# Final Chebyshev step, layer-norm feed and fp8 matmul tail regrouped by column chunks, with the first layer-norm row work moved earlier on Pool

A Trainium2 kernel in raw Bass, reviewed for correctness before it was run.

## The reference

~~~python
import numpy as np
import jax
import jax.numpy as jnp
def _softmax(x, axis=-1):
    return jax.nn.softmax(x, axis=axis)
def _gelu(x):
    return jax.nn.gelu(x, approximate=True)
def _silu(x):
    return jax.nn.silu(x)
def _sigmoid(x):
    return jax.nn.sigmoid(x)
def _layernorm(x, axis=-1, eps=1e-05):
    m = jnp.mean(x, axis=axis, keepdims=True)
    v = jnp.var(x, axis=axis, keepdims=True)
    return (x - m) / jnp.sqrt(v + eps)
def _scatter_add(tgt, idx, src, axis=0):
    return tgt.at[idx].add(src)
def _segment_sum(src, seg, n):
    return jax.ops.segment_sum(src, seg, n)
kernel_name = 'mk_gnn_ffn_d2_gnn_r8_407905'
def setup_inputs(seed: int=0):
    np.random.seed(seed)
    _w = jnp.asarray
    def _rec_inputs():
        import jax
        import jax.numpy as jnp
        _gk = jax.random.key(seed)
        x = -0.0002928 + 1 * jax.random.normal(jax.random.fold_in(_gk, 1), (1024, 512), jnp.float32)
        src = jax.random.randint(jax.random.fold_in(_gk, 2), (32768,), 0, 1024, jnp.int32)
        dst = jax.random.randint(jax.random.fold_in(_gk, 3), (32768,), 0, 1024, jnp.int32)
        _o = jnp.argsort(dst, stable=True)
        src = src[_o]
        dst = dst[_o]
        return (x, src, dst)
    x, src, dst = _rec_inputs()
    def _L0_gnn_setup():
        import jax, jax.numpy as jnp
        import numpy as np
        N_NODES = 1024
        N_EDGES = 32768
        D_IN = 512
        D_OUT = 512
        key = jax.random.key(seed)
        k1, k2, k3 = jax.random.split(key, 3)
        x = jax.random.normal(k1, (N_NODES, D_IN), dtype=jnp.float32)
        edge_index = jax.random.randint(k2, (2, N_EDGES), 0, N_NODES, dtype=jnp.int64)
        weight = jax.random.normal(k3, (D_IN, D_OUT), dtype=jnp.float32)
        bias = jnp.zeros((D_OUT,), dtype=jnp.float32)
        return {'x': x, 'edge_index': edge_index, 'weight': weight, 'bias': bias}
    _L0_gnn_all = _L0_gnn_setup()
    _L0_gnn_in = {k: v for k, v in _L0_gnn_all.items() if k in ('weight', 'bias')}
    del _L0_gnn_all
    def _L0_ffn_setup():
        import jax, jax.numpy as jnp
        import numpy as np
        S, B, D, F, E, K = (1024, 2, 512, 256, 8, 2)
        key = jax.random.key(seed)
        ks = jax.random.split(key, 12)
        s = lambda *sh: 1.0 / np.sqrt(sh[0])
        inp = {'x': jax.random.normal(ks[0], (S, B, D), dtype=jnp.float32), 'Wg': jax.random.normal(ks[1], (D, E), dtype=jnp.float32) * s(D), 'bg': jnp.zeros((E,), dtype=jnp.float32), 'W1': jax.random.normal(ks[2], (E, D, F), dtype=jnp.float32) * s(D), 'b1': jnp.zeros((E, F), dtype=jnp.float32), 'W2': jax.random.normal(ks[3], (E, F, D), dtype=jnp.float32) * s(F), 'b2': jnp.zeros((E, D), dtype=jnp.float32), 'Ws1': jax.random.normal(ks[4], (D, F), dtype=jnp.float32) * s(D), 'bs1': jnp.zeros((F,), dtype=jnp.float32), 'Ws2': jax.random.normal(ks[5], (F, D), dtype=jnp.float32) * s(F), 'bs2': jnp.zeros((D,), dtype=jnp.float32)}
        return inp
    _L0_ffn_all = _L0_ffn_setup()
    _L0_ffn_in = {k: v for k, v in _L0_ffn_all.items() if k in ('Wg', 'bg', 'W1', 'b1', 'W2', 'b2', 'Ws1', 'bs1', 'Ws2', 'bs2')}
    del _L0_ffn_all
    def _L1_gnn_setup():
        import jax, jax.numpy as jnp
        import numpy as np
        N_NODES = 2500
        N_EDGES = 18750
        IN_C = 512
        OUT_C = 512
        K_INIT = 7
        def _spmm(row, col, lap, x, num_nodes):
            msgs = lap[:, None] * x[col]
            return jax.ops.segment_sum(msgs, row, num_segments=num_nodes)
        key = jax.random.key(seed)
        k1, k2, k3, k4 = jax.random.split(key, 4)
        x = jax.random.normal(k1, (N_NODES, IN_C), dtype=jnp.float32)
        edge_index = jax.random.randint(k2, (2, N_EDGES), 0, N_NODES, dtype=jnp.int32)
        bound = 1.0 / np.sqrt(IN_C * (K_INIT + 1))
        weight = jax.random.uniform(k3, (K_INIT + 1, IN_C, OUT_C), dtype=jnp.float32, minval=-bound, maxval=bound)
        bias = jax.random.uniform(k4, (OUT_C,), dtype=jnp.float32, minval=-bound, maxval=bound)
        return {'x': x, 'edge_index': edge_index, 'weight': weight, 'bias': bias}
    _L1_gnn_all = _L1_gnn_setup()
    _L1_gnn_in = {k: v for k, v in _L1_gnn_all.items() if k in ('weight', 'bias')}
    del _L1_gnn_all
    def _L1_ffn_setup():
        import jax, jax.numpy as jnp
        import numpy as np
        FP8_MAX = 448.0
        K, N = (512, 512)
        key = jax.random.key(seed)
        kx, kw = jax.random.split(key)
        x = jax.random.normal(kx, (8, 1024, K), dtype=jnp.float32)
        weight = jax.random.normal(kw, (K, N), dtype=jnp.float32) * 0.02
        return {'x': x, 'weight': weight}
    _L1_ffn_all = _L1_ffn_setup()
    _L1_ffn_in = {k: v for k, v in _L1_ffn_all.items() if k in ('weight',)}
    del _L1_ffn_all
    return {'x': x, 'src': src, 'dst': dst, 'L0_gnn_weight': _L0_gnn_in['weight'], 'L0_gnn_bias': _L0_gnn_in['bias'], 'L0_ffn_Wg': _L0_ffn_in['Wg'], 'L0_ffn_bg': _L0_ffn_in['bg'], 'L0_ffn_W1': _L0_ffn_in['W1'], 'L0_ffn_b1': _L0_ffn_in['b1'], 'L0_ffn_W2': _L0_ffn_in['W2'], 'L0_ffn_b2': _L0_ffn_in['b2'], 'L0_ffn_Ws1': _L0_ffn_in['Ws1'], 'L0_ffn_bs1': _L0_ffn_in['bs1'], 'L0_ffn_Ws2': _L0_ffn_in['Ws2'], 'L0_ffn_bs2': _L0_ffn_in['bs2'], 'L1_gnn_weight': _L1_gnn_in['weight'], 'L1_gnn_bias': _L1_gnn_in['bias'], 'L1_ffn_weight': _L1_ffn_in['weight']}
def reference(x, src, dst, L0_gnn_weight, L0_gnn_bias, L0_ffn_Wg, L0_ffn_bg, L0_ffn_W1, L0_ffn_b1, L0_ffn_W2, L0_ffn_b2, L0_ffn_Ws1, L0_ffn_bs1, L0_ffn_Ws2, L0_ffn_bs2, L1_gnn_weight, L1_gnn_bias, L1_ffn_weight):
    import jax
    import jax.numpy as jnp
    def _L0_gnn_ref(x, edge_index, weight, bias):
        import jax, jax.numpy as jnp
        import numpy as np
        N_NODES = 1024
        N_EDGES = 32768
        D_IN = 512
        D_OUT = 512
        n = x.shape[0]
        adj = jnp.zeros((n, n), dtype=x.dtype)
        adj = adj.at[edge_index[0], edge_index[1]].set(1.0)
        adj = adj.at[edge_index[1], edge_index[0]].set(1.0)
        adj = adj + jnp.eye(n, dtype=x.dtype)
        deg = jnp.sum(adj, axis=1)
        dinv = 1.0 / jnp.sqrt(deg)
        adj = adj * dinv[:, None] * dinv[None, :]
        return adj @ (x @ weight) + bias
    def _L0_ffn_ref(x, Wg, bg, W1, b1, W2, b2, Ws1, bs1, Ws2, bs2):
        import jax, jax.numpy as jnp
        import numpy as np
        S, B, D, F, E, K = (1024, 2, 512, 256, 8, 2)
        gate_logits = jnp.einsum('sbd,de->sbe', x, Wg) + bg
        weights, selected = jax.lax.top_k(gate_logits, K)
        weights = jax.nn.softmax(weights.astype(jnp.float32), axis=-1)
        onehot = jax.nn.one_hot(selected, E, dtype=weights.dtype)
        comb = jnp.einsum('sbk,sbke->sbe', weights, onehot)
        h = jax.nn.relu(jnp.einsum('sbd,edf->sbef', x, W1) + b1)
        y = jnp.einsum('sbef,efd->sbed', h, W2) + b2
        out = jnp.einsum('sbe,sbed->sbd', comb, y)
        hs = jax.nn.relu(jnp.einsum('sbd,df->sbf', x, Ws1) + bs1)
        shared = jnp.einsum('sbf,fd->sbd', hs, Ws2) + bs2
        out = out + 1.0 / K * shared
        return out
    def _L1_gnn_ref(x, edge_index, weight, bias):
        import jax, jax.numpy as jnp
        import numpy as np
        N_NODES = 2500
        N_EDGES = 18750
        IN_C = 512
        OUT_C = 512
        K_INIT = 7
        def _spmm(row, col, lap, x, num_nodes):
            msgs = lap[:, None] * x[col]
            return jax.ops.segment_sum(msgs, row, num_segments=num_nodes)
        row, col = (edge_index[0], edge_index[1])
        num_nodes = x.shape[0]
        Kw = weight.shape[0]
        deg = jax.ops.segment_sum(jnp.ones_like(row, dtype=x.dtype), row, num_segments=num_nodes)
        dinv = jnp.where(deg > 0, jax.lax.rsqrt(jnp.maximum(deg, 1e-30)), 0.0)
        lap = -dinv[row] * dinv[col]
        Tx_0 = x
        out = Tx_0 @ weight[0]
        Tx_1 = _spmm(row, col, lap, x, num_nodes)
        out = out + Tx_1 @ weight[1]
        for k in range(2, Kw):
            Tx_2 = 2.0 * _spmm(row, col, lap, Tx_1, num_nodes) - Tx_0
            out = out + Tx_2 @ weight[k]
            Tx_0, Tx_1 = (Tx_1, Tx_2)
        return out + bias
    def _L1_ffn_ref(x, weight):
        import jax, jax.numpy as jnp
        import numpy as np
        FP8_MAX = 448.0
        K, N = (512, 512)
        B, S, _ = x.shape
        x2d = x.reshape(-1, K)
        x_amax = jnp.max(jnp.abs(x2d))
        x_scale = FP8_MAX / jnp.maximum(x_amax, 1e-12)
        x_fp8 = jnp.clip(x2d * x_scale, -FP8_MAX, FP8_MAX).astype(jnp.float8_e4m3fn)
        w_amax = jnp.max(jnp.abs(weight))
        w_scale = FP8_MAX / jnp.maximum(w_amax, 1e-12)
        w_fp8 = jnp.clip(weight.T * w_scale, -FP8_MAX, FP8_MAX).astype(jnp.float8_e4m3fn)
        res = jnp.matmul(x_fp8.astype(jnp.float32), w_fp8.astype(jnp.float32).T)
        out = res * (1.0 / x_scale * (1.0 / w_scale))
        return out.reshape(B, S, N).astype(x.dtype)
    edge_index = jnp.stack([src, dst])
    x = x + _L0_gnn_ref(_layernorm(x, axis=-1), edge_index, L0_gnn_weight, L0_gnn_bias)
    x = x + _L0_ffn_ref(_layernorm(x, axis=-1)[None], L0_ffn_Wg, L0_ffn_bg, L0_ffn_W1, L0_ffn_b1, L0_ffn_W2, L0_ffn_b2, L0_ffn_Ws1, L0_ffn_bs1, L0_ffn_Ws2, L0_ffn_bs2)[0]
    x = x + _L1_gnn_ref(_layernorm(x, axis=-1), edge_index, L1_gnn_weight, L1_gnn_bias)
    x = x + _L1_ffn_ref(_layernorm(x, axis=-1)[None], L1_ffn_weight)[0]
    return x
_drawn_inputs = setup_inputs
def setup_inputs(seed=0):
    import zlib
    import numpy as np
    out = dict(_drawn_inputs(seed))
    spreads = {'L0_gnn_bias': (0.0, 0.1),
     'L0_ffn_bg': (0.0, 0.1),
     'L0_ffn_b1': (0.0, 0.463),
     'L0_ffn_b2': (0.0, 0.321),
     'L0_ffn_bs1': (0.0, 0.676),
     'L0_ffn_bs2': (0.0, 0.468)}
    factors = {'L1_gnn_bias': 8.0}
    for name, (base, spread) in spreads.items():
        noise = np.random.default_rng([zlib.crc32(name.encode()), seed]).standard_normal(out[name].shape)
        drawn = base * np.exp(spread * noise) if base else spread * noise
        out[name] = jnp.asarray(drawn.astype(out[name].dtype))
    for name, factor in factors.items():
        out[name] = (out[name] * factor).astype(out[name].dtype)
    return out
~~~

## The kernel before

This version passed the check below.

Parts that the change does not touch are left out, as marked.

~~~python
from contextlib import ExitStack
import concourse.bass as bass
from concourse import mybir
F32 = mybir.dt.float32
F32R = mybir.dt.float32r
BF16 = mybir.dt.bfloat16
I32 = mybir.dt.int32
U32 = mybir.dt.uint32
ALU = mybir.AluOpType
ACT = mybir.ActivationFunctionType
AX_X = mybir.AxisListType.X
ABSMAX = bass.bass_isa.ReduceOp.absmax
MAX = bass.bass_isa.ReduceOp.max
P = 128
N = 1024
D = 512
NB = N // P
KD = D // P
E = 32768
PAIRS = E // (2 * P)
TILES = E // P
WD = 16
NW = N // WD
SH = P // WD
SL = N // SH
WG = 512 // SL
NG = NW // WG
TPW = TILES // NW
BEFORE = 3
VIS = TPW + 2 * BEFORE
CHUNK = TPW * WG
ACT_COLS = 6
ACT_FROM = 3
RING = 4
NE = 9
F = 256
FB = F // P
KC = 8
EPS = 1e-5
FP8_MAX = 448.0
EXACT = 4096
HALVES = N // 512
CK = 64 + NE
KB = 1024
MAGIC = 1.5 * 2.0 ** 20
GCN_BANKS = (0, 1, 4, 5)
BT_BANKS = (2, 3, 6, 7)
def build(nc, x_in, src_in, dst_in, w0_in, bias0_in, wg_in, bg_in, w1_in, b1_in, w2_in, b2_in,
          wc_in, bias1_in, wf_in, out):
    ctx = ExitStack()
    with ctx:
# ... lines 52 to 54 left out
        def sem(name):
            return ctx.enter_context(nc.semaphore(name))
        AT = at("AT", [P, NB, N], F32R, 0)
# ... lines 58 to 60 left out
        U = 80
# ... lines 62 to 82 left out
        S = at("S", [P, NB, N], F32R, U + 0)
        B = at("B", [P, NB, N], BF16, U + 32)
# ... lines 85 to 129 left out
        tab = at("tab", [1, 2 * NW + 1], I32, U + 75)
        w_hi = [[at(f"w{k + 1}_hi{i}", [P, KD, F] if k == 0 else [P, FB, D], F32R, U + (32, 16)[i] + 4 * k)
                 for k in range(2)] for i in range(2)]
        w_lo = [[at(f"w{k + 1}_lo{i}", [P, KD, F] if k == 0 else [P, FB, D], F32R, U + (32, 16)[i] + 8 + 4 * k)
                 for k in range(2)] for i in range(2)]
        w_raw = [[at(f"w{k + 1}_raw{i}", [P, KD, F] if k == 0 else [P, FB, D], F32, U + 96 + 8 * i + 4 * k)
                  for k in range(2)] for i in range(2)]
        h_hi = [at(f"h_hi{i}", [P, FB, N], F32R, U + 48 + 16 * i) for i in range(2)]
# ... lines 138 to 147 left out
        pair = at("pair", [P, 5, NB], F32, U + 91.5)
        comb2 = at("comb2", [P, NB, NE], F32, U + 91.6875)
        gate_rows = at("gate_rows", [16, N], F32, U + 92)
        comb_parts = at("comb_parts", [P, NB, CK], F32R, U + 0)
        b2_raw = at("b2_raw", [P, D], F32, U + 4)
        wc_hi = [at(f"wc_hi{i}", [P, KD, D], F32R, U + (0, 96)[i]) for i in range(2)]
        wc_lo = [at(f"wc_lo{i}", [P, KD, D], F32R, U + (8, 104)[i]) for i in range(2)]
        wc_raw = at("wc_raw", [P, KD, D], F32, U + 112)
        b = [at(f"b{i}", [P, NB, D], F32, U + 32 - 16 * i) for i in range(2)]
        c_hi = [at("c_hi0", [P, NB, D], F32R, U + 48), at("c_hi1", [P, NB, D], F32R, 64)]
        c_lo = [at("c_lo0", [P, NB, D], F32R, U + 64), at("c_lo1", [P, NB, D], F32R, U + 80)]
        xr = at("xr", [P, NB, D], F32, 64)
        bias1 = at("bias1", [P, D], F32, U + 80)
        deg_row = at("deg_row", [1, N], F32, U + 92)
        xhT = at("xhT", [P, KD, N], F32, U + 32)
        xq = at("xq", [P, KD, N], BF16, U + 84)
        wq = at("wq", [P, KD, D], BF16, U + 0)
        qtmp_w = [[at(f"qtmp_w{c}{n}", [P, 1, D], F32, U + 4 + 6 * c + 2 * n) for n in range(3)] for c in range(2)]
        qtmp_x = [[at(f"qtmp_x{c}{n}", [P, 2, 512], F32, U + (4, 48)[c] + 4 * n) for n in range(3)] for c in range(2)]
        scaled_out = at("scaled_out", [P, 4, D], F32, U + 60)
        bank = [ctx.enter_context(nc.psum_tensor(f"bank{i}", [P, 512], F32)) for i in range(8)]
        x_spill = nc.dram_tensor("x_spill", [P, NB, D], F32, kind="Internal").ap()
        edges_in = sem("edges_in")
        x_ld = [sem(f"x_ld{m}") for m in range(NB)]
        w0_ld = sem("w0_ld")
        small_ld = sem("small_ld")
        bias0_ld = sem("bias0_ld")
        consts = sem("consts")
        w0_split = sem("w0_split")
        wg_split = sem("wg_split")
        wg_hi_done = sem("wg_hi_done")
        idx_rows = sem("idx_rows")
        idx_turned = sem("idx_turned")
        idx_kept = sem("idx_kept")
        off_ready = sem("off_ready")
        off_row = sem("off_row")
        path_ready = sem("path_ready")
# ... lines 185 to 245 left out
        big_ready = sem("big_ready")
        deg1_done = sem("deg1_done")
        deg1_kept = sem("deg1_kept")
        deg1_pow = sem("deg1_pow")
        dinv1_ready = sem("dinv1_ready")
        b_zero = sem("b_zero")
        wc_ld = sem("wc_ld")
        wchi_done = sem("wchi_done")
        wclo_done = sem("wclo_done")
        xw_done = sem("xw_done")
        xw_taken = sem("xw_taken")
        prop_done = sem("prop_done")
        b_done = sem("b_done")
        chi_done = sem("chi_done")
        clo_done = sem("clo_done")
        x_back = sem("x_back")
        bias1_ld = sem("bias1_ld")
        xr_ready = sem("xr_ready")
        x3_ready = sem("x3_ready")
        wamax = sem("wamax")
        wamax_all = sem("wamax_all")
        wq_ready = sem("wq_ready")
        block_amax = sem("block_amax")
        xamax = sem("xamax")
        xamax_all = sem("xamax_all")
        xT_kept = sem("xT_kept")
        wscale_ready = sem("wscale_ready")
        w_scaled = sem("w_scaled")
        xscale_ready = sem("xscale_ready")
        x_scaled = sem("x_scaled")
        round_step = sem("round_step")
        xq_ready = sem("xq_ready")
        fp8_done = sem("fp8_done")
        fp8_scaled = sem("fp8_scaled")
        out_ready_pool = sem("out_ready_pool")
        out_ready = sem("out_ready")
        stored = sem("stored")
# ... lines 283 to 287 left out
        def _(sp):
# ... lines 289 to 333 left out
            with sp.Fori(2, KC) as s:
                load_cheb(s)
            sp.wait_ge(wchi_done, KC)
            sp.wait_ge(wclo_done, KC)
            sp.dma_start(wc_raw[:, :, :], wf_in.rearrange("(k p) n -> p k n", p=P)).then_inc(wc_ld, 16)
            sp.wait_ge(spilled, 16 * NB)
            sp.wait_ge(prop_done, (KC - 2) * NB)
            sp.dma_start(xr[:, :, :], x_spill).then_inc(x_back, 16)
            sp.dma_start(bias1[:, :], bias1_in.partition_broadcast(P)).then_inc(bias1_ld, 16)
            for m in range(NB):
# ... lines 344 to 350 left out
        def _(pool):
# ... lines 352 to 375 left out
            with pool.If(other > 0):
# ... lines 377 to 380 left out
                iota(wstart[:, 1:2], [[0, 1]], WD, WD, slow_consts)
                nc.gpsimd.memset(ones_w[:, :], 1.0).then_inc(slow_consts, 1)
                iota(iotap[:, 0, :], [[1, PAIRS]], PAIRS, 0, slow_consts)
                iota(iotap[:, 1, :], [[1, PAIRS]], 1, 0, slow_consts)
                nc.gpsimd.memset(tri[:, :], 1.0).then_inc(slow_step, 1)
                pool.wait_ge(slow_step, 1)
                nc.gpsimd.affine_select(out=tri[:, :], in_=tri[:, :], compare_op=ALU.is_ge, fill=0.0, base=-1,
                                        pattern=[[1, NW + 1]], channel_multiplier=-1).then_inc(slow_consts, 1)
            def ln_rows(i, m):
                pool.wait_ge(ln_var[i], m + 1)
                link(nc.gpsimd.tensor_scalar(veps[:, i, m:m + 1], meanvar[:, i, m, 1:2], EPS, None, ALU.add))
                link(nc.gpsimd.tensor_tensor(rstd[:, i, m:m + 1], veps[:, i, m:m + 1], nhalf[:, 0:1], ALU.pow))
                nc.gpsimd.tensor_scalar(shift[:, i, m:m + 1], meanvar[:, i, m, 0:1], rstd[:, i, m:m + 1], -1.0,
                                        ALU.mult, ALU.mult).then_inc(ln_rstd[i], 1)
            def split_lo(out_lo, raw, hi, done):
                nc.gpsimd.tensor_tensor(out_lo, raw, hi.bitcast(F32), ALU.subtract).then_inc(done, 1)
            pool.wait_ge(wg_hi_done, 1)
            split_lo(wg_hilo[:, :, 8:16], wg_raw[:, :, :], wg_hilo[:, :, 0:8], wg_split)
            pool.wait_ge(w0_split, 1)
            split_lo(w0_lo[:, :, :], w0_raw[:, :, :], w0_hi[:, :, :], w0_split)
            def x_biased(m):
                pool.wait_ge(ln_norm[0], m + 1)
                nc.gpsimd.tensor_tensor(x[:, m, :], x[:, m, :], bias0[:, :], ALU.add).then_inc(xb_ready, 1)
            def binary(m):
                for g in (2 * m, 2 * m + 1):
                    pool.wait_ge(win_placed[g % 4], 16 * WG * (g // 4 + 1))
                nc.gpsimd.tensor_scalar(B[:, m, :], AT[:, m, :].bitcast(F32), 1.0, None, ALU.min).then_inc(b_ready, 1)
            pool.wait_ge(bias0_ld, 16)
            for m in range(NB):
                ln_rows(0, m)
                if m:
                    x_biased(m - 1)
                    binary(m - 1)
            x_biased(NB - 1)
            for m in range(NB):
                pool.wait_ge(s_rows, m + 1)
                d = S[:, m, m * P:(m + 1) * P]
                link(nc.gpsimd.tensor_scalar(degs[:, 1, m:m + 1], degs[:, 0, m:m + 1], 1.0, None, ALU.add))
                nc.gpsimd.tensor_tensor(degs[:, 2, m:m + 1], degs[:, 1, m:m + 1], nhalf[:, 0:1], ALU.pow).then_inc(dinv0_ready, 1)
                nc.gpsimd.tensor_tensor(d, d.bitcast(F32), ident[:, :], ALU.add).then_inc(s_ready, 1)
            def expert_lo(k, e, i):
                pool.wait_ge(whi_done[k], e + 1)
                split_lo(w_lo[i][k][:, :, :], w_raw[i][k][:, :, :], w_hi[i][k][:, :, :], wlo_done[k])
            for k in range(2):
                expert_lo(k, 0, 0)
            for m in range(NB):
                ln_rows(1, m)
            def hidden_lo(n, i, j):
                pool.wait_ge(hhi_done, n + 1)
                f, half = j % FB, j // FB
                cols = slice(half * 512, half * 512 + 512)
                split_lo(h_lo[i][:, f, cols], hrelu[:, j % 2, :], h_hi[i][:, f, cols], hlo_done)
            expert_lo(0, 1, 1)
            for j in range(4):
# ... lines 435 to 460 left out
            pool.wait_ge(degmax_ready, 1)
            nc.gpsimd.partition_all_reduce(few[:, 1:2], few[:, 0:1], P, MAX).then_inc(big_all, 1)
            def cheb_lo(s, i):
                pool.wait_ge(wchi_done, s + 1)
# ... lines 465 to 477 left out
            def xr_biased(m):
                nc.gpsimd.tensor_tensor(xr[:, m, :], xr[:, m, :], bias1[:, :], ALU.add).then_inc(xr_ready, 1)
            for m in range(3):
                xr_biased(m)
            pool.wait_ge(wamax, 1)
            nc.gpsimd.partition_all_reduce(few[:, 3:4], few[:, 2:3], P, ABSMAX).then_inc(wamax_all, 1)
            for m in range(NB):
                if m + 3 < NB:
                    xr_biased(m + 3)
                ln_rows(3, m)
            pool.wait_ge(xamax, 1)
            nc.gpsimd.partition_all_reduce(few[:, 7:8], few[:, 6:7], P, ABSMAX).then_inc(xamax_all, 1)
            for m in range(4):
                pool.wait_ge(fp8_scaled, m + 1)
                nc.gpsimd.tensor_tensor(b[1][:, m, :], b[1][:, m, :], scaled_out[:, m, :], ALU.add).then_inc(out_ready_pool, 1)
        @block.scalar
        def _(act):
            def copy(out_ap, in_ap, done, scale=1.0):
                nc.scalar.activation(out_ap, in_ap, ACT.Copy, scale=scale).then_inc(done, 1)
            def normalise(i, m, rows):
                act.wait_ge(ln_rstd[i], m + 1)
# ... lines 499 to 502 left out
                nc.scalar.activation(xh[:, m % 2, :], rows, ACT.Identity, bias=shift[:, i, m:m + 1],
                                     scale=rstd[:, i, m:m + 1]).then_inc(ln_norm[i], 1)
            def turn_hi(i, m):
                act.wait_ge(ln_turned[i], m + 1)
# ... lines 507 to 573 left out
            hidden_bias(0, 0)
            def gate_copy(half):
                act.wait_ge(gate_done, half + 1)
                copy(gate_rows[:, half * 512:half * 512 + 512], bank[2 + half][0:16, :], gate_kept)
            expert_hi(0, 1, 1, 0)
# ... lines 579 to 608 left out
            for g in range(2):
                act.wait_ge(combT_done, g + 1)
                copy(combT[0:CK, g * 512:(g + 1) * 512], bank[6 + g][0:CK, :], combT_kept)
            moe_step(7, 1, 3, refill=False)
            def cheb_hi(s, i):
                act.wait_ge(wc_ld, 16 * (s + 1))
                if not isinstance(s, int) or s >= 2:
                    act.wait_ge(xw_done, NB * (s - 1))
                copy(wc_hi[i][:, :, :], wc_raw[:, :, :], wchi_done)
            cheb_hi(0, 0)
            for m in range(NB + 1):
                if m < NB:
                    normalise(2, m, x[:, m, :])
                if m == NB - 1:
                    for half in range(HALVES):
                        act.wait_ge(deg_rows, half + 1)
                        copy(deg_row[:, half * 512:half * 512 + 512], bank[2 + half][0:1, :], deg_rows_kept)
                if m:
                    turn_hi(2, m - 1)
                if m == NB - 2:
                    cheb_hi(1, 1)
            def scaled_hi(s, m, i):
                act.wait_ge(b_done, NB * s + m + 1)
                copy(c_hi[i][:, m, :], b[i][:, m, :], chi_done, scale=degs[:, 4, m:m + 1])
            act.wait_ge(dinv1_ready, 1)
            act.wait_ge(spilled, 16 * NB)
            for m in range(NB):
                scaled_hi(0, m, 0)
            with act.Fori(0, 3) as t:
                for j in range(2):
                    s = 2 * t + 1 + j
                    for m in range(NB):
                        scaled_hi(s, m, 1 - j)
                        if m == 0:
                            cheb_hi(s + 1, j)
            for m in range(NB + 1):
                if m < NB:
                    act.wait_ge(x3_ready, m + 1)
                    normalise(3, m, b[1][:, m, :])
                if m:
                    act.wait_ge(ln_turned[3], m)
                    copy(xhT[:, :, (m - 1) * P:m * P],
                         bank[6 + (m - 1) % 2][:, :].rearrange("p (k n) -> p k n", k=KD), xT_kept)
                if m == 1:
                    act.wait_ge(wscale_ready, 1)
                    for k in range(KD):
                        copy(wc_raw[:, k, :], wc_raw[:, k, :], w_scaled, scale=few[:, 4:5])
            act.wait_ge(xscale_ready, 1)
            act.wait_ge(xT_kept, NB)
            for half in range(HALVES):
                for k in (0, 2):
                    part = xhT[:, k:k + 2, half * 512:half * 512 + 512]
                    copy(part, part, x_scaled, scale=few[:, 16:17])
            act.wait_ge(xscale_ready, 2)
            for m in range(4):
                act.wait_ge(fp8_done, m + 1)
                copy(scaled_out[:, m, :], bank[m][:, :], fp8_scaled, scale=few[:, 18:19])
        @block.vector
        def _(dve):
            chain = [0, 0]
            def new_chain():
                chain[:] = [chain[0] + 1, 0]
            def link(ins):
                chain[1] += 1
                ins.then_inc(dve_step[chain[0]], 1)
                dve.wait_ge(dve_step[chain[0]], chain[1])
            def ln_stats(i, m, rows):
                link(nc.vector.bn_stats(stats[:, m, :], rows))
                nc.vector.bn_aggr(meanvar[:, i, m, :], stats[:, m, :]).then_inc(ln_var[i], 1)
            def turn_lo(i, m):
                dve.wait_ge(ln_hi[i], m + 1)
                cols = slice(m * P, (m + 1) * P)
                nc.vector.tensor_tensor(xT_lo[:, :, cols], bank[6 + m % 2][:, :].rearrange("p (k n) -> p k n", k=KD),
                                        xT_hi[:, :, cols].bitcast(F32), ALU.subtract).then_inc(ln_lo[i], 1)
            dve.wait_ge(edges_in, 32)
            halves = dst_i[:, :].rearrange("p (h n) -> p h n", h=2)
# ... lines 685 to 687 left out
            link(nc.vector.tensor_reduce(tilemm_i[:, 1, :], halves, AX_X, ALU.max))
            nc.vector.scalar_tensor_tensor(joint[:, :], dst_i[:, :], float(SH), shi_i[:, :], ALU.mult, ALU.add).then_inc(idx_rows, 1)
            nc.vector.tensor_copy(slo[:, :], slo_i[:, :]).then_inc(idx_rows, 1)
            link(nc.vector.tensor_scalar(tilewin[:, :, :], tilemm_i[:, :, :], N - WD, None, ALU.bitwise_and))
# ... lines 692 to 696 left out
            nc.vector.tensor_scalar(off[:, 2:3], off[:, 0:1], float(BEFORE), None, ALU.subtract)
            link(nc.vector.tensor_scalar(off[:, 3:4], off[:, 1:2], -1.0, -float(VIS - 1 - BEFORE), ALU.mult, ALU.add))
            nc.vector.tensor_tensor(off[:, 0:1], off[:, 2:3], off[:, 3:4], ALU.max).then_inc(off_ready, 1)
            dve.wait_ge(idx_turned, 1)
# ... lines 701 to 812 left out
            for m in range(NB + 2):
                if m < NB:
                    dve.wait_ge(gcn_done, m + 1)
                    dve.wait_ge(xb_ready, m + 1)
                    nc.vector.scalar_tensor_tensor(x[:, m, :], bank[GCN_BANKS[m % 4]][:, :], degs[:, 2, m:m + 1], x[:, m, :],
                                                   ALU.mult, ALU.add).then_inc(gcn_kept, 1)
                    dve.wait_ge(gcn_kept, m + 1)
                    ln_stats(1, m, x[:, m, :])
                if m >= 2:
                    turn_lo(1, m - 2)
            def hidden_hi(n, i, j):
                dve.wait_ge(relu_done, n + 1)
                f, half = j % FB, j // FB
                nc.vector.tensor_copy(h_hi[i][:, f, half * 512:half * 512 + 512], hrelu[:, j % 2, :]).then_inc(hhi_done, 1)
            for j in range(3):
                hidden_hi(j, 0, j)
# ... lines 829 to 850 left out
            link(last)
            nc.vector.tensor_tensor(comb[:, :, 0:8], sel1[:, :, :], sel2[:, :, :], ALU.add).then_inc(comb_ready, 1)
            dve.wait_ge(comb_ready, 1)
            nc.vector.tensor_scalar(comb2[:, :, :], comb[:, :, :], 2.0, None, ALU.mult).then_inc(comb2_ready, 1)
            for j in range(4):
                hidden_hi(4 + j, 1, j)
            def expert_added(e, m):
# ... lines 858 to 860 left out
                else:
                    weight = comb[:, m, bass.ds(e, 1)]
                nc.vector.scalar_tensor_tensor(x[:, m, :], bank[4 + m % 2][:, :], weight, x[:, m, :], ALU.mult, ALU.add).then_inc(moe_added, 1)
            def block_max(m):
                return nc.vector.tensor_reduce(few[:, 8 + m:9 + m], AT[:, m, :].bitcast(F32), AX_X, ALU.max)
            def moe_step(e, i, max_of_AT=False):
                for j in range(4):
                    hidden_hi(4 * (e + 1) + j, 1 - i, j)
# ... lines 869 to 871 left out
                for m in range(NB):
# ... lines 873 to 875 left out
                    if max_of_AT and m == 5:
                        link(block_max(7))
                        nc.vector.tensor_reduce(few[:, 0:1], few[:, 8:8 + NB], AX_X, ALU.max).then_inc(degmax_ready, 1)
            for m in range(NB):
                expert_added(0, m)
# ... lines 881 to 884 left out
            for m in range(NB + 2):
# ... lines 886 to 889 left out
                if m == 3:
                    dve.wait_ge(big_all, 1)
                    nc.vector.tensor_scalar(bigflag[0:1, 0:1], few[0:1, 1:2], float(EXACT), None, ALU.is_gt).then_inc(big_ready, 1)
                if m >= 2:
                    turn_lo(2, m - 2)
            def take_xw(s, m, i):
                dve.wait_ge(xw_done, NB * s + m + 1)
                nc.vector.tensor_tensor(b[i][:, m, :], bank[m % 4][:, :], b[i][:, m, :], ALU.subtract).then_inc(xw_taken, 1)
            def propagate(s, m, i, factor, banks=4):
                dve.wait_ge(prop_done, NB * (s - 1) + m + 1)
                dve.wait_ge(xw_taken, NB * s + m + 1)
                return nc.vector.scalar_tensor_tensor(b[i][:, m, :], bank[4 + m % banks][:, :], degs[:, factor, m:m + 1], b[i][:, m, :],
                                                      ALU.mult, ALU.add).then_inc(b_done, 1)
            def scaled_lo(s, m, i):
                dve.wait_ge(chi_done, NB * s + m + 1)
# ... lines 905 to 914 left out
            for m in range(NB + 1):
                if m < NB:
                    dve.wait_ge(xw_done, m + 1)
                    nc.vector.tensor_copy(b[0][:, m, :], bank[m % 4][:, :]).then_inc(b_done, 1)
                    dve.wait_ge(b_done, m + 1)
                    nc.vector.engine_nop().then_inc(xw_taken, 1)
                if m:
                    scaled_lo(0, m - 1, 0)
# ... lines 923 to 933 left out
            with dve.Fori(0, 3) as t:
                for j in range(2):
                    cheb_step(2 * t + 1 + j, 1 - j)
            def round_pair(pair_no, stages, outs, values, tmp, done, ready, ready_count):
                for stage_no in stages:
                    for c in range(2):
# ... lines 940 to 947 left out
                        if stage_no == 1:
                            op = nc.vector.tensor_scalar(mags[:, :, :], exps[:, :, :], 2.0 ** -6, MAGIC, ALU.max, ALU.mult)
                        if stage_no == 2:
                            op = nc.vector.scalar_tensor_tensor(sums[:, :, :], v, -FP8_MAX, mags[:, :, :], ALU.max, ALU.add)
                        if stage_no == 3:
                            op = nc.vector.scalar_tensor_tensor(outs[c], sums[:, :, :], 256.0 * MAGIC + FP8_MAX, mags[:, :, :],
                                                                ALU.min, ALU.subtract)
                        op.then_inc(done if stage_no == 3 else round_step, 1)
            def scale_of(amax_all, scale, guarded):
                link(nc.vector.tensor_scalar(guarded, amax_all, 1e-12, None, ALU.max))
                link(nc.vector.reciprocal(scale, guarded))
                return nc.vector.tensor_scalar(scale, scale, FP8_MAX, None, ALU.mult)
            def round_weights(n, stages):
                ks = [slice(2 * n + c, 2 * n + c + 1) for c in range(2)]
                if n and stages[0] == 0:
                    dve.wait_ge(wq_ready, 2)
                round_pair(n, stages, [wq[:, k, :] for k in ks], [wc_raw[:, k, :] for k in ks], qtmp_w, wq_ready, w_scaled, 2 * n + 1)
            def round_x(half):
                cols, ks = slice(half * 512, half * 512 + 512), [slice(0, 2), slice(2, 4)]
                dve.wait_ge(wq_ready, KD)
                if half:
                    dve.wait_ge(xq_ready, 2)
                round_pair(2 + half, range(4), [xq[:, k, cols] for k in ks], [xhT[:, k, cols] for k in ks], qtmp_x, xq_ready, x_scaled,
                           2 * half + 1)
            S7 = KC - 1
            take_xw(S7, 0, 1)
            take_xw(S7, 1, 1)
            dve.wait_ge(wc_ld, 16 * (KC + 1))
            nc.vector.tensor_reduce(few[:, 2:3], wc_raw[:, :, :].rearrange("p k n -> p (k n)"), AX_X, ALU.max,
                                    apply_absolute_value=True).then_inc(wamax, 1)
            for m in range(NB + 1):
                if m < NB:
                    propagate(S7, m, 1, 6, banks=2)
                    if m + 2 < NB:
                        take_xw(S7, m + 2, 1)
                    dve.wait_ge(b_done, NB * S7 + m + 1)
                    dve.wait_ge(xr_ready, m + 1)
                    nc.vector.tensor_tensor(b[1][:, m, :], b[1][:, m, :], xr[:, m, :], ALU.add).then_inc(x3_ready, 1)
                    dve.wait_ge(x3_ready, m + 1)
                    ln_stats(3, m, b[1][:, m, :])
                if m == 0:
                    dve.wait_ge(wamax_all, 1)
                    scale_of(few[:, 3:4], few[:, 4:5], few[:, 5:6]).then_inc(wscale_ready, 1)
                if m:
                    dve.wait_ge(ln_norm[3], m)
                    nc.vector.tensor_reduce(few[:, 8 + m - 1:8 + m], xh[:, (m - 1) % 2, :], AX_X, ALU.max,
                                            apply_absolute_value=True).then_inc(block_amax, 1)
                if 2 <= m < 6:
                    round_weights((m - 2) // 2, (range(2), range(2, 4))[m % 2])
            dve.wait_ge(block_amax, NB)
            nc.vector.tensor_reduce(few[:, 6:7], few[:, 8:8 + NB], AX_X, ALU.max).then_inc(xamax, 1)
            link(nc.vector.reciprocal(few[:, 5:6], few[:, 4:5]))
            dve.wait_ge(xamax_all, 1)
            scale_of(few[:, 7:8], few[:, 16:17], few[:, 17:18]).then_inc(xscale_ready, 1)
            dve.wait_ge(xscale_ready, 1)
            link(nc.vector.reciprocal(few[:, 17:18], few[:, 16:17]))
            nc.vector.tensor_tensor(few[:, 18:19], few[:, 17:18], few[:, 5:6], ALU.mult).then_inc(xscale_ready, 1)
            for half in range(HALVES):
                round_x(half)
            dve.wait_ge(xscale_ready, 2)
            for m in range(4, NB):
                dve.wait_ge(fp8_done, m + 1)
                nc.vector.scalar_tensor_tensor(b[1][:, m, :], bank[m][:, :], few[:, 18:19], b[1][:, m, :],
                                               ALU.mult, ALU.add).then_inc(out_ready, 1)
        @block.tensor
        def _(pe):
            def mm(out_ap, lhsT, rhs, start, stop):
                return nc.tensor.matmul(out_ap, lhsT, rhs, start=start, stop=stop)
            def product(out_ap, terms):
                for n, (a, c) in enumerate(terms):
                    last = mm(out_ap, a, c, n == 0, n == len(terms) - 1)
                return last
            def turn(i, m):
                pe.wait_ge(ln_norm[i], m + 1)
                if m >= 2:
                    pe.wait_ge(ln_lo[i] if i < 3 else xT_kept, m - 1)
                for k in range(KD):
                    last = nc.tensor.transpose(bank[6 + m % 2][:, k * P:(k + 1) * P], xh[:, m % 2, k * P:(k + 1) * P], ident[:, :])
                last.then_inc(ln_turned[i], 1)
            def x_times(w_hi_ap, w_lo_ap, m):
                rows = slice(m * P, (m + 1) * P)
                t = []
                for k in range(KD):
                    t.append((xT_hi[:, k, rows], w_hi_ap[:, k, :]))
                    t.append((xT_hi[:, k, rows], w_lo_ap[:, k, :]))
# ... lines 1033 to 1042 left out
            def y_block(m):
# ... lines 1044 to 1047 left out
                if m >= 2:
                    pe.wait_ge(y_kept, m - 1)
                product(bank[4 + m % 2][:, :], x_times(w0_hi, w0_lo, m)).then_inc(y_done, 1)
            def between(kt):
                turn(0, kt)
# ... lines 1053 to 1074 left out
            def general_path():
                pe.wait_ge(slow_consts, 8)
                pe.wait_ge(diag_ready, 2)
                mm(bank[3][0:NW, 0:2 * PAIRS], ones_w[:, :], diag[:, :, :], True, True).then_inc(pair_rows, 1)
                pe.wait_ge(wcol_ready, 1)
                mm(bank[3][0:1, 0:NW + 1], wcol[:, 3:4], tri[:, :], True, True)
                mm(bank[3][0:1, P:P + NW], wcol[:, 2:3], ident[0:NW, 0:NW], True, True).then_inc(tab_rows, 1)
                pe.wait_ge(tab_ready, 2)
                for kt in range(NB):
# ... lines 1084 to 1141 left out
            def hidden_part(i, j):
# ... lines 1143 to 1145 left out
                for k in range(KD):
                    t.append((w_hi[i][0][:, k, fs], xT_hi[:, k, cols]))
                    t.append((w_hi[i][0][:, k, fs], xT_lo[:, k, cols]))
                    t.append((w_lo[i][0][:, k, fs], xT_hi[:, k, cols]))
                product(bank[j][:, :], t).then_inc(h_done, 1)
            def hidden(e, i):
                pe.wait_ge(whi_done[0], e + 1)
                pe.wait_ge(wlo_done[0], e + 1)
                for j in range(4):
                    pe.wait_ge(relu_done, 4 * (e - 1) + j + 1)
                    hidden_part(i, j)
            def gate_logits(half):
                cols = slice(half * 512, half * 512 + 512)
                for k in range(KD):
                    mm(bank[2 + half][0:16, :], wg_hilo[:, k, :], xT_hi[:, k, cols], k == 0, False)
                    last = mm(bank[2 + half][0:8, :], wg_hilo[:, k, 0:8], xT_lo[:, k, cols], False, k == KD - 1)
                last.then_inc(gate_done, 1)
            def expert_out(e, i, last=False):
                pe.wait_ge(whi_done[1], e + 1)
                pe.wait_ge(wlo_done[1], e + 1)
                for m in range(NB):
# ... lines 1167 to 1181 left out
                    if last:
                        t.append((combT[0:CK, rows], b2_parts[0:CK, :]))
                    product(bank[4 + m % 2][:, :], t).then_inc(moe_done, 1)
                    if last and m >= 2:
                        turn(2, m - 2)
# ... lines 1187 to 1226 left out
            def xw(s, m, i):
# ... lines 1228 to 1230 left out
                if isinstance(s, int) and s == 0:
                    pe.wait_ge(ln_lo[2], m + 1)
                    if m >= 4:
                        pe.wait_ge(b_done, m - 3)
                else:
                    pe.wait_ge(xw_taken, NB * s + m - 3)
                product(bank[m % 4][:, :], x_times(wc_hi[i], wc_lo[i], m)).then_inc(xw_done, 1)
            def prop(s, m, i, cast, banks):
                pe.wait_ge(clo_done, NB * s)
                if m >= banks:
                    pe.wait_ge(b_done, NB * s + m - banks + 1)
                rows = slice(m * P, (m + 1) * P)
                t = [(cast(AT[:, k, rows]), cast(part[:, k, :])) for k in range(NB) for part in (c_hi[i], c_lo[i])]
                product(bank[4 + m % banks][:, :], t).then_inc(prop_done, 1)
            def cheb(cast):
                for half in range(HALVES):
                    product(bank[2 + half][0:2, :], [(cast(onecol[:, :]), cast(AT[:, k, half * 512:half * 512 + 512])) for k in range(NB)])\
                        .then_inc(deg_rows, 1)
                turn(2, NB - 2)
# ... lines 1250 to 1258 left out
                pe.wait_ge(deg1_kept, 1)
                def step(s, i, final=False):
                    xw(s, 0, i)
                    xw(s, 1, i)
                    for m in range(NB):
                        prop(s, m, 1 - i, cast, 2 if final else 4)
                        if m + 2 < NB:
                            xw(s, m + 2, i)
                        if final and m >= 2:
                            turn(3, m - 2)
                with pe.Fori(0, 3) as t:
                    for j in range(2):
                        step(2 * t + 1 + j, 1 - j)
                step(KC - 1, 1, final=True)
            pe.wait_ge(big_ready, 1)
            big = pe.value_load(bigflag[0:1, 0:1], min_val=0, max_val=1)
            with pe.If(big > 0):
                cheb(lambda ap: ap.bitcast(F32))
            with pe.Else():
                cheb(lambda ap: ap)
            turn(3, NB - 2)
            turn(3, NB - 1)
            pe.wait_ge(wq_ready, KD)
            for half in range(HALVES):
                for k in (0, 2):
                    pe.wait_ge(xq_ready, 2 * half + k // 2 + 1)
                    for m in range(4 * half, 4 * half + 4):
                        rows = slice(m * P, (m + 1) * P)
                        mm(bank[m][:, :], xq[:, k, rows], wq[:, k, :], k == 0, False)
                        last = mm(bank[m][:, :], xq[:, k + 1, rows], wq[:, k + 1, :], False, k == 2)
                        if k == 2:
                            last.then_inc(fp8_done, 1)
def kernel(x, src, dst, L0_gnn_weight, L0_gnn_bias, L0_ffn_Wg, L0_ffn_bg, L0_ffn_W1, L0_ffn_b1,
           L0_ffn_W2, L0_ffn_b2, L0_ffn_Ws1, L0_ffn_bs1, L0_ffn_Ws2, L0_ffn_bs2,
           L1_gnn_weight, L1_gnn_bias, L1_ffn_weight):
    import numpy as np
    import concourse.bacc as bacc
    from concourse.bass_utils import run_bass_kernel_spmd
    rows = lambda a: np.asarray(a)
    arrays = {
        "x_in": rows(x),
        "src_in": rows(src).reshape(PAIRS, 2 * P),
        "dst_in": rows(dst).reshape(PAIRS, 2 * P),
        "w0_in": rows(L0_gnn_weight),
        "bias0_in": rows(L0_gnn_bias),
        "wg_in": rows(L0_ffn_Wg),
        "bg_in": rows(L0_ffn_bg),
        "w1_in": np.concatenate([rows(L0_ffn_W1), rows(L0_ffn_Ws1)[None]]),
        "b1_in": np.concatenate([rows(L0_ffn_b1), rows(L0_ffn_bs1)[None]]).reshape(NE * FB, P).T,
        "w2_in": np.concatenate([rows(L0_ffn_W2), rows(L0_ffn_Ws2)[None]]),
# ... lines 1309 to 1313 left out
    arrays = {n: np.ascontiguousarray(a) for n, a in arrays.items()}
    nc = bacc.Bacc("TRN2", target_bir_lowering=False, num_devices=1)
    aps = [nc.dram_tensor(n, a.shape, mybir.dt.from_np(a.dtype), kind="ExternalInput").ap() for n, a in arrays.items()]
    out = nc.dram_tensor("out", [N, D], F32, kind="ExternalOutput").ap()
# ... lines 1318 to 1321 left out
~~~

## The change

The change shortens the dependent chain at the end of the kernel. The residual `xr` is added to `b[1]` before the last propagation arrives, so layer-norm statistics follow `propagate` directly, and weight scaling and rounding start one block sooner. The fp8 activations are scaled and rounded in 256-column chunks over all of K, so each output block is one contiguous accumulation that can start once its chunk is ready. On Pool, the first layer-norm row computation no longer waits behind the `w0` split.

~~~diff
--- before.py
+++ after.py
@@ -162,9 +162,9 @@
         xhT = at("xhT", [P, KD, N], F32, U + 32)
         xq = at("xq", [P, KD, N], BF16, U + 84)
         wq = at("wq", [P, KD, D], BF16, U + 0)
         qtmp_w = [[at(f"qtmp_w{c}{n}", [P, 1, D], F32, U + 4 + 6 * c + 2 * n) for n in range(3)] for c in range(2)]
-        qtmp_x = [[at(f"qtmp_x{c}{n}", [P, 2, 512], F32, U + (4, 48)[c] + 4 * n) for n in range(3)] for c in range(2)]
+        qtmp_x = [[at(f"qtmp_x{c}{n}", [P, KD, 2 * P], F32, U + (4, 48)[c] + 4 * n) for n in range(3)] for c in range(2)]
         scaled_out = at("scaled_out", [P, 4, D], F32, U + 60)
         bank = [ctx.enter_context(nc.psum_tensor(f"bank{i}", [P, 512], F32)) for i in range(8)]
         x_spill = nc.dram_tensor("x_spill", [P, NB, D], F32, kind="Internal").ap()
         edges_in = sem("edges_in")
@@ -260,9 +260,9 @@
         clo_done = sem("clo_done")
         x_back = sem("x_back")
         bias1_ld = sem("bias1_ld")
         xr_ready = sem("xr_ready")
-        x3_ready = sem("x3_ready")
+        x_added = sem("x_added")
         wamax = sem("wamax")
         wamax_all = sem("wamax_all")
         wq_ready = sem("wq_ready")
         block_amax = sem("block_amax")
@@ -395,8 +395,9 @@
             def split_lo(out_lo, raw, hi, done):
                 nc.gpsimd.tensor_tensor(out_lo, raw, hi.bitcast(F32), ALU.subtract).then_inc(done, 1)
             pool.wait_ge(wg_hi_done, 1)
             split_lo(wg_hilo[:, :, 8:16], wg_raw[:, :, :], wg_hilo[:, :, 0:8], wg_split)
+            ln_rows(0, 0)
             pool.wait_ge(w0_split, 1)
             split_lo(w0_lo[:, :, :], w0_raw[:, :, :], w0_hi[:, :, :], w0_split)
             def x_biased(m):
                 pool.wait_ge(ln_norm[0], m + 1)
@@ -405,13 +406,12 @@
                 for g in (2 * m, 2 * m + 1):
                     pool.wait_ge(win_placed[g % 4], 16 * WG * (g // 4 + 1))
                 nc.gpsimd.tensor_scalar(B[:, m, :], AT[:, m, :].bitcast(F32), 1.0, None, ALU.min).then_inc(b_ready, 1)
             pool.wait_ge(bias0_ld, 16)
-            for m in range(NB):
+            for m in range(1, NB):
                 ln_rows(0, m)
-                if m:
-                    x_biased(m - 1)
-                    binary(m - 1)
+                x_biased(m - 1)
+                binary(m - 1)
             x_biased(NB - 1)
             for m in range(NB):
                 pool.wait_ge(s_rows, m + 1)
                 d = S[:, m, m * P:(m + 1) * P]
@@ -642,24 +642,23 @@
                         if m == 0:
                             cheb_hi(s + 1, j)
             for m in range(NB + 1):
                 if m < NB:
-                    act.wait_ge(x3_ready, m + 1)
+                    act.wait_ge(b_done, NB * (KC - 1) + m + 1)
                     normalise(3, m, b[1][:, m, :])
                 if m:
                     act.wait_ge(ln_turned[3], m)
                     copy(xhT[:, :, (m - 1) * P:m * P],
                          bank[6 + (m - 1) % 2][:, :].rearrange("p (k n) -> p k n", k=KD), xT_kept)
-                if m == 1:
+                if m == 0:
                     act.wait_ge(wscale_ready, 1)
                     for k in range(KD):
                         copy(wc_raw[:, k, :], wc_raw[:, k, :], w_scaled, scale=few[:, 4:5])
             act.wait_ge(xscale_ready, 1)
             act.wait_ge(xT_kept, NB)
-            for half in range(HALVES):
-                for k in (0, 2):
-                    part = xhT[:, k:k + 2, half * 512:half * 512 + 512]
-                    copy(part, part, x_scaled, scale=few[:, 16:17])
+            for c in range(4):
+                part = xhT[:, :, c * 2 * P:(c + 1) * 2 * P]
+                copy(part, part, x_scaled, scale=few[:, 16:17])
             act.wait_ge(xscale_ready, 2)
             for m in range(4):
                 act.wait_ge(fp8_done, m + 1)
                 copy(scaled_out[:, m, :], bank[m][:, :], fp8_scaled, scale=few[:, 18:19])
@@ -962,39 +961,44 @@
                 if n and stages[0] == 0:
                     dve.wait_ge(wq_ready, 2)
                 round_pair(n, stages, [wq[:, k, :] for k in ks], [wc_raw[:, k, :] for k in ks], qtmp_w, wq_ready, w_scaled, 2 * n + 1)
             def round_x(half):
-                cols, ks = slice(half * 512, half * 512 + 512), [slice(0, 2), slice(2, 4)]
+                cols = [slice(c * 2 * P, (c + 1) * 2 * P) for c in (2 * half, 2 * half + 1)]
                 dve.wait_ge(wq_ready, KD)
                 if half:
                     dve.wait_ge(xq_ready, 2)
-                round_pair(2 + half, range(4), [xq[:, k, cols] for k in ks], [xhT[:, k, cols] for k in ks], qtmp_x, xq_ready, x_scaled,
+                round_pair(2 + half, range(4), [xq[:, :, c] for c in cols], [xhT[:, :, c] for c in cols], qtmp_x, xq_ready, x_scaled,
                            2 * half + 1)
             S7 = KC - 1
+            def add_x(m):
+                dve.wait_ge(xw_taken, NB * S7 + m + 1)
+                dve.wait_ge(xr_ready, m + 1)
+                nc.vector.tensor_tensor(b[1][:, m, :], b[1][:, m, :], xr[:, m, :], ALU.add).then_inc(x_added, 1)
             take_xw(S7, 0, 1)
             take_xw(S7, 1, 1)
+            add_x(0)
+            add_x(1)
             dve.wait_ge(wc_ld, 16 * (KC + 1))
             nc.vector.tensor_reduce(few[:, 2:3], wc_raw[:, :, :].rearrange("p k n -> p (k n)"), AX_X, ALU.max,
                                     apply_absolute_value=True).then_inc(wamax, 1)
             for m in range(NB + 1):
                 if m < NB:
+                    dve.wait_ge(x_added, m + 1)
                     propagate(S7, m, 1, 6, banks=2)
+                    dve.wait_ge(b_done, NB * S7 + m + 1)
+                    ln_stats(3, m, b[1][:, m, :])
                     if m + 2 < NB:
                         take_xw(S7, m + 2, 1)
-                    dve.wait_ge(b_done, NB * S7 + m + 1)
-                    dve.wait_ge(xr_ready, m + 1)
-                    nc.vector.tensor_tensor(b[1][:, m, :], b[1][:, m, :], xr[:, m, :], ALU.add).then_inc(x3_ready, 1)
-                    dve.wait_ge(x3_ready, m + 1)
-                    ln_stats(3, m, b[1][:, m, :])
+                        add_x(m + 2)
                 if m == 0:
                     dve.wait_ge(wamax_all, 1)
                     scale_of(few[:, 3:4], few[:, 4:5], few[:, 5:6]).then_inc(wscale_ready, 1)
                 if m:
                     dve.wait_ge(ln_norm[3], m)
                     nc.vector.tensor_reduce(few[:, 8 + m - 1:8 + m], xh[:, (m - 1) % 2, :], AX_X, ALU.max,
                                             apply_absolute_value=True).then_inc(block_amax, 1)
-                if 2 <= m < 6:
-                    round_weights((m - 2) // 2, (range(2), range(2, 4))[m % 2])
+                if 1 <= m < 5:
+                    round_weights((m - 1) // 2, (range(2), range(2, 4))[(m - 1) % 2])
             dve.wait_ge(block_amax, NB)
             nc.vector.tensor_reduce(few[:, 6:7], few[:, 8:8 + NB], AX_X, ALU.max).then_inc(xamax, 1)
             link(nc.vector.reciprocal(few[:, 5:6], few[:, 4:5]))
             dve.wait_ge(xamax_all, 1)
@@ -1278,17 +1282,11 @@
                 cheb(lambda ap: ap)
             turn(3, NB - 2)
             turn(3, NB - 1)
             pe.wait_ge(wq_ready, KD)
-            for half in range(HALVES):
-                for k in (0, 2):
-                    pe.wait_ge(xq_ready, 2 * half + k // 2 + 1)
-                    for m in range(4 * half, 4 * half + 4):
-                        rows = slice(m * P, (m + 1) * P)
-                        mm(bank[m][:, :], xq[:, k, rows], wq[:, k, :], k == 0, False)
-                        last = mm(bank[m][:, :], xq[:, k + 1, rows], wq[:, k + 1, :], False, k == 2)
-                        if k == 2:
-                            last.then_inc(fp8_done, 1)
+            for m in range(NB):
+                pe.wait_ge(xq_ready, m // 2 + 1)
+                product(bank[m][:, :], [(xq[:, k, m * P:(m + 1) * P], wq[:, k, :]) for k in range(KD)]).then_inc(fp8_done, 1)
 def kernel(x, src, dst, L0_gnn_weight, L0_gnn_bias, L0_ffn_Wg, L0_ffn_bg, L0_ffn_W1, L0_ffn_b1,
            L0_ffn_W2, L0_ffn_b2, L0_ffn_Ws1, L0_ffn_bs1, L0_ffn_Ws2, L0_ffn_bs2,
            L1_gnn_weight, L1_gnn_bias, L1_ffn_weight):
     import numpy as np
~~~

## The check

The check is the build for the chip, then a run in the instruction-level simulator with its race detector on. The run must end, and the outputs must be finite and agree with the reference within bounds. The ways it can end:

A. it passes
B. a data race: two accesses to the same memory (SBUF, PSUM or DRAM) that nothing orders, a PSUM bank conflict among them
C. a semaphore race: a wait that different increments can meet, or an increment or clear that is not ordered with a wait and can change what the wait sees
D. deadlock or hang: instructions wait on each other for ever, whether the build finds the cycle, the simulator stops, or the run times out
E. NaN or inf turns up in an output or on the way
F. wrong values: finite, but they differ from the reference by more than the check allows
G. a read of memory that was never written or still holds another tile's data, or an access out of bounds
H. the build refuses the kernel: no space, an operand or instruction that the hardware rules do not allow, or a check of the builder such as low-precision accumulation
I. the chip stops the program with an error

## The review, before the run

**`b[1]` in the last step (highest risk).** Each row now has three DVE writers: `take_xw`, `add_x`, `propagate`.
- `add_x` waits `xw_taken` for `NB * S7 + m + 1` = 57+m. Steps 0 to 6 supply 56, so this names the right row.
- `propagate` is preceded by `dve.wait_ge(x_added, m + 1)`, and `add_x` is issued in order 0, 1, 2, …, 7.
- `ln_stats` waits `b_done` 57+m.
- ACT's new wait, `NB * (KC - 1) + m + 1`, is also 57+m. `propagate` is now the last writer, so `b_done` is the correct signal.
- The sum is only reassociated: prop·f + (xw − b + xr). The difference is fp32 rounding.

**`xr` and deadlock.**
- The preamble needs `xr_ready` 2 before `wamax`. Pool issues `xr_biased(0..2)` before it waits on `wamax`, and the `xr` load needs `prop_done` 48, from step 6.
- `add_x(2)` needs 3, which Pool has already given.
- `add_x(m+2)` for m ≥ 1 needs m+3. Pool reaches that after `ln_rows(3, m-2)`, whose statistics came two DVE iterations earlier.
- No cycle was found.

**PE against DVE.**
- `xw(7, m+2)` needs `xw_taken` 56+m−1, and `prop(7, m)` needs `b_done` 56+m−1. DVE gives both in iterations up to m−2.
- Moving `take_xw` after `ln_stats` only delays it.

**Weight scaling.**
- ACT waits for `wscale_ready` at m = 0, after `normalise(3,0)`. DVE raises it at the end of its own m = 0 work, which needs nothing later from ACT.
- `round_weights` at DVE m = 1 needs `w_scaled`, which ACT gives before `normalise(3,1)`.
- m = 1..4 gives (n, stages) = (0, 0-1), (0, 2-3), (1, 0-1), (1, 2-3), the same order as before. Counts based on `round_step` therefore hold.
- `qtmp_w` at U+4..16 lies over `wc_hi[0]`/`wc_lo[0]`, last read by step 6's `xw`. DVE has already waited for `xw_done` 57.

**`xh` reuse.** `normalise(3, m+1)` needs `ln_rstd`, hence DVE's `ln_stats` of iteration m+1. That follows iteration m's maximum over the same `xh` half. This order survives.

**Chunked x.**
- `[P, KD, 2 * P]` fp32 is 4 KiB, the same as `[P, 2, 512]`, so the map is unchanged: U+4..16 and U+48..60. `scaled_out` starts at U+60.
- `xhT[:, :, c]`, `xq[:, :, c]` and the temporaries are all [P, 4, 256].
- ACT's four `x_scaled` increments follow c = 0..3. `2 * half + 1` is therefore still the count for the first chunk of each half.
- `xq_ready` 2 still protects the temporaries before half 1.

**fp8 matmul.**
- Block m reads columns m·128, which lie in chunk m//2. The wait `m // 2 + 1` gives 1,1,2,2,3,3,4,4.
- Each bank holds one group, opened and closed by `product`. `fp8_done` still counts in order of m.
- Banks 0-3 were last read by `take_xw`, banks 4-5 by `propagate`, and banks 6-7 by ACT's `xhT` copies. All precede the first `xq_ready`.
- The first blocks finish earlier, so ACT and Pool may write `scaled_out` and `b[1]` during later rounding. Those bytes (U+60..68, U+16..32) are disjoint from the rounding buffers.

**Pool prologue (least trusted, because DVE's early code is left out).**
- `ln_rows(0, 0)` now stands before `pool.wait_ge(w0_split, 1)`. It would hang only if `ln_stats(0,0)` depended on the `w0_lo` split.
- The visible reader of `w0_lo` is `y_block`, which itself needs layer-normed x.
- The loop runs 1..7, so `ln_rstd[0]` still reaches 8. `x_biased` and `binary` keep their counts and stay behind `bias0_ld`.
- `normalise(0,0)` may now run sooner. A hidden overlap of `xh` with `w0_raw` would matter, but `xh` lives to the end of the kernel, so sharing is unlikely.

**Names.** No visible use of `x3_ready` remains.

Chances: A 92%, B 2%, C 1%, D 2%, E 0.5%, F 1%, G 0.5%, H 0.5%, I 0.5%.

Forecast: A

## The result

The version passed the check.

## Which parts matter

Each of these was run through the same check:

- the change without its part at lines 995 to 1290 (from `if 2 <= m < 6:`) of the kernel before: failed with a data race ("RaceCondition: Single-core race (core 0) / READ(xq_170) without proper synchronization with prior op WRITE(xq_170) which is DVE instruction #566, but this READ is only synchronized with DVE instructions through #565. / Prior Instruction I-9490 : DVE TensorScalarPtr wait:S[round_step]>=18 out=[dt.bfloat16@xq_170_set+256:[[4096, 128], [1024, 4], [1, 256]]] in=[dt.float32@qtmp_x12_183_set:[[1024, 128], [1, 1024]], 402653632, dt.float32@qtmp_x11_182_set:[[1024, 128], [1, 1024]]] op0=AluOpType.min reverse0=False op1=AluOpType.subtract reverse1=False apply_tra")

## Why

**Chunk shape against matmul order.** This is the one place a run decides. `round_x` now writes `xq[:, :, c]`: two 256-column chunks per half, each over all four K planes. The new PE loop reads block m only in columns m·128 to m·128+127, inside chunk m // 2, after `pe.wait_ge(xq_ready, m // 2 + 1)`. Blocks 0 to 7 wait for 1, 1, 2, 2, 3, 3, 4, 4.

The run without the part at lines 995 to 1290 put back the old loop, whose wait is `2 * half + k // 2 + 1`. For half 0 and k = 0 that is 1, yet the loop goes on to blocks 2 and 3, columns 256 to 511. That is the second chunk, which raises the count to 2. The detector named exactly this write: its output starts at offset 256 with four planes of 256 columns, and its input is `qtmp_x12`.

The `round_step` value agrees. By the visible stage loop each pair adds six, so two weight pairs and the first x pair make 18, the full count before the second chunk's last stage. The old wait was sound only while the first signal meant two K planes over 512 columns.

The same part also holds the earlier `round_weights` trips. The message concerns only `xq`, so that piece was not tested apart (not run).

**`b[1]` in the last step.** Three DVE instructions write each row. `add_x` waits for `xw_taken` of `NB * S7 + m + 1`, which is 57 + m; steps 0 to 6 supply 56. `propagate` follows `dve.wait_ge(x_added, m + 1)`, and `ln_stats` waits for `b_done` at 57 + m. ACT uses the same value, `NB * (KC - 1) + m + 1`. Since `propagate` is now the last writer, `b_done` marks the complete row. Without the `x_added` wait, no visible semaphore would order `propagate` behind `add_x` on row 0; for rows 1 to 7 the previous trip's `b_done` wait names a DVE instruction later than that row's `add_x` (not run).

**Progress.** The preamble's two `add_x` calls and the one in trip 0 need `xr_ready` up to 3. Pool gives three before it waits for `wamax`. Later, `add_x(m + 2)` needs m + 3, from Pool's trip m − 1, which comes after `ln_rows(3, m - 2)`; its statistics are two DVE trips old. Had Pool given only one before that wait, `add_x(1)` would stand in front of the reduce that raises `wamax`, and Pool would wait on it for ever (not run).

**Weight scaling.** ACT scales `wc_raw` after `wscale_ready`, which DVE raises in trip 0 after the absolute-maximum reduce has been answered through Pool. The condition `1 <= m < 5` with `(m - 1)` in both places keeps the four stage groups in their old order. The temporaries over `wc_hi[0]` and `wc_lo[0]` are free because `take_xw(S7, 0, 1)` has waited for `xw_done` 57, past every step 6 product.

**Buffers and banks.** `[P, KD, 2 * P]` is 4 KiB per partition, like the shape it replaces. Each of the eight final products owns one bank and one accumulation group.

**Pool prologue.** `ln_rows(0, 0)` moves ahead of the `w0` wait and the loop starts at 1, so `ln_rstd[0]` still reaches 8. Early DVE and ACT code is left out, so the pass, not the reading, closes this.

The evidence does not settle which other single pieces are indispensable, or whether the kernel became faster.

## On a chip

The pass says nothing about whether the shorter tail saves time on a chip, and nothing shown measures it. The Trainium skill's "VectorE: DVE Perf Modes" warns that consecutive Vector instructions do not make a read-after-write safe by themselves; the code's waits on `xw_taken`, `x_added` and `b_done` cover the changed `b[1]` chain. Whether the chip's arithmetic rounds every fp8 value near a boundary as the simulator does is open, and nothing shown settles it.

## The review in hindsight

The forecast was right. The step that counted most was "Block m reads columns m·128, which lie in chunk m//2. The wait `m // 2 + 1` gives 1,1,2,2,3,3,4,4." The reverted run failed at that boundary, between the new chunks and the waits of the old loop. The review checked the new wait but did not work out that the old one would have been wrong for blocks 2 and 3, which would have shown how tightly the two edits belong together.

It gave the least trust to the Pool prologue because of left-out lines. That was a fair statement of what could not be read, though the run shown points to the `xq` handoff as a place where a half-made change breaks.

The argument on `xh` reuse ordered the new writer against DVE's maximum but did not speak of the other visible reader, PE's `turn`. Visible code orders that: ACT's loop waits on `ln_turned[3]` for `m` in trip m, before trip m + 1 writes the same half again, so this is a gap in the text and not an error. The counts for `xw_taken`, `b_done` and `xr_ready` hold when worked through again.

## What to carry to other kernels

When a producer is regrouped, for example from row planes to column chunks, work out again what each value of its semaphore means in bytes, and check every consumer's wait against that. The total count can stay at four while a wait for one now covers different columns, as the reverted matmul loop showed. When an add moves ahead of another update of the same row, find the new last writer, let later readers wait on its signal, and cover each read-after-write on the Vector engine with a wait or an explicit drain.
